# Sharing the weighting of gathered key/value rows between the Vector and Scalar engines, with the matching semaphores and step order

A Trainium2 kernel in raw Bass, reviewed for correctness before it was run.

## The reference

~~~python
import numpy as np
import jax
import jax.numpy as jnp
def _softmax(x, axis=-1):
    return jax.nn.softmax(x, axis=axis)
def _gelu(x):
    return jax.nn.gelu(x, approximate=True)
def _silu(x):
    return jax.nn.silu(x)
def _sigmoid(x):
    return jax.nn.sigmoid(x)
def _layernorm(x, axis=-1, eps=1e-05):
    m = jnp.mean(x, axis=axis, keepdims=True)
    v = jnp.var(x, axis=axis, keepdims=True)
    return (x - m) / jnp.sqrt(v + eps)
def _scatter_add(tgt, idx, src, axis=0):
    return tgt.at[idx].add(src)
def _segment_sum(src, seg, n):
    return jax.ops.segment_sum(src, seg, n)
kernel_name = 'mk_vit_tower_cls_d1_tok_img256_r4_6ada4c'
def setup_inputs(seed: int=0):
    np.random.seed(seed)
    _w = jnp.asarray
    def _rec_inputs():
        import jax
        import jax.numpy as jnp
        _rk = jax.random.key(seed)
        x = -0.000596345 + 1.00056 * jax.random.normal(jax.random.fold_in(_rk, 1), (128, 64, 64, 3), jnp.float32)
        cls_tok = 0.02 * jax.random.normal(jax.random.fold_in(_rk, 5), (1, 1, 64), jnp.float32)
        return (x, cls_tok)
    x, cls_tok = _rec_inputs()
    def _L0_tok_setup():
        import jax, jax.numpy as jnp
        import numpy as np
        from jax import lax
        NEG_SLOPE = 0.01
        def leaky(v):
            return jnp.where(v >= 0, v, NEG_SLOPE * v)
        key = jax.random.key(seed)
        ks = jax.random.split(key, 12)
        B, H, W = (16, 64, 64)
        width, mx, my, L, nl = (32, 16, 16, 3, 4)
        scale = 1.0 / (width * width)
        return {'x': jax.random.normal(ks[0], (B, H, W, 3), jnp.float32), 'input_grid': jax.random.uniform(ks[1], (H, W, 2), jnp.float32), 'P_w': jax.random.normal(ks[2], (5, width), jnp.float32) * 0.3, 'P_b': jax.random.normal(ks[3], (width,), jnp.float32) * 0.05, 'spec_wr': jax.random.uniform(ks[4], (nl, width, width, mx, my), jnp.float32) * scale, 'spec_wi': jax.random.uniform(ks[5], (nl, width, width, mx, my), jnp.float32) * scale, 'conv_w': jax.random.normal(ks[6], (nl, width, width, L, L), jnp.float32) * 0.05, 'conv_b': jax.random.normal(ks[7], (nl, width), jnp.float32) * 0.05, 'Q1_w': jax.random.normal(ks[8], (width, width), jnp.float32) * 0.15, 'Q1_b': jax.random.normal(ks[9], (width,), jnp.float32) * 0.05, 'Q2_w': jax.random.normal(ks[10], (width, 1), jnp.float32) * 0.15, 'Q2_b': jax.random.normal(ks[11], (1,), jnp.float32) * 0.05}
    _L0_tok_all = _L0_tok_setup()
    _L0_tok_in = {k: v for k, v in _L0_tok_all.items() if k in ('input_grid', 'P_w', 'P_b', 'spec_wr', 'spec_wi', 'conv_w', 'conv_b', 'Q1_w', 'Q1_b', 'Q2_w', 'Q2_b')}
    del _L0_tok_all
    def _L0_attn_setup():
        import jax, jax.numpy as jnp
        import numpy as np
        import math
        NUM_HEADS = 8
        HEAD_SIZE = 32
        def get_alibi_slopes(n_heads):
            def pow2_slopes(n):
                start = 2.0 ** (-2.0 ** (-(math.log2(n) - 3)))
                ratio = start
                return [start * ratio ** i for i in range(n)]
            if math.log2(n_heads).is_integer():
                return np.array(pow2_slopes(n_heads), dtype=np.float32)
            cp2 = 2 ** math.floor(math.log2(n_heads))
            extra = pow2_slopes(2 * cp2)[0::2][:n_heads - cp2]
            return np.array(pow2_slopes(cp2) + extra, dtype=np.float32)
        ALIBI_SLOPES = jnp.asarray(get_alibi_slopes(NUM_HEADS))
        key = jax.random.key(seed)
        ks = jax.random.split(key, 6)
        B, T, C = (32, 128, 64)
        s = 1.0 / math.sqrt(C)
        return {'x': jax.random.normal(ks[0], (B, T, C), dtype=jnp.float32), 'Wq': jax.random.normal(ks[1], (C, NUM_HEADS * HEAD_SIZE), dtype=jnp.float32) * s, 'Wk': jax.random.normal(ks[2], (C, NUM_HEADS * HEAD_SIZE), dtype=jnp.float32) * s, 'Wv': jax.random.normal(ks[3], (C, NUM_HEADS * HEAD_SIZE), dtype=jnp.float32) * s, 'Wo': jax.random.normal(ks[4], (NUM_HEADS * HEAD_SIZE, C), dtype=jnp.float32) * s, 'bo': jax.random.normal(ks[5], (C,), dtype=jnp.float32) * 0.01}
    _L0_attn_all = _L0_attn_setup()
    _L0_attn_in = {k: v for k, v in _L0_attn_all.items() if k in ('Wq', 'Wk', 'Wv', 'Wo', 'bo')}
    del _L0_attn_all
    def _L0_ffn_setup():
        import jax, jax.numpy as jnp
        import numpy as np
        DIM = 64
        HEADS = 8
        NUM_KEYS = 64
        NUM_KV = NUM_KEYS ** 2
        PK_TOPK = 16
        FINAL_TOPK = 16
        DIM_KEY = DIM // 2
        P = 2
        def _pk(x, Wq_pk, pk_keys):
            b, n, _ = x.shape
            q = (x @ Wq_pk).reshape(b, n, P, HEADS, DIM_KEY).transpose(2, 0, 1, 3, 4)
            sim = jnp.einsum('pbnhd,pkhd->pbnhk', q, pk_keys)
            scores, idx = jax.lax.top_k(sim, PK_TOPK)
            idx0 = idx[0]
            idx1 = idx[1] * NUM_KEYS
            index = (idx0[..., :, None] + idx1[..., None, :]).reshape(b, n, HEADS, PK_TOPK * PK_TOPK)
            score = (scores[0][..., :, None] + scores[1][..., None, :]).reshape(b, n, HEADS, PK_TOPK * PK_TOPK)
            final_scores, pk_idx = jax.lax.top_k(score, FINAL_TOPK)
            final_indices = jnp.take_along_axis(index, pk_idx, axis=-1)
            final_scores = jax.nn.softmax(final_scores, axis=-1)
            return (final_scores, final_indices)
        key = jax.random.key(seed)
        ks = jax.random.split(key, 7)
        b, n = (2, 256)
        std = 0.02
        x = jax.random.normal(ks[0], (b, n, DIM), dtype=jnp.float32)
        Wq_pk = jax.random.normal(ks[1], (DIM, P * HEADS * DIM_KEY), dtype=jnp.float32) * std
        pk_keys = jax.random.normal(ks[2], (P, NUM_KEYS, HEADS, DIM_KEY), dtype=jnp.float32) * std
        Wq = jax.random.normal(ks[3], (DIM, HEADS * DIM), dtype=jnp.float32) * std
        keys_table = jax.random.normal(ks[4], (NUM_KV * HEADS, DIM), dtype=jnp.float32) * std
        values_table = jax.random.normal(ks[5], (NUM_KV * HEADS, DIM), dtype=jnp.float32) * std
        Wo = jax.random.normal(ks[6], (DIM * HEADS, DIM), dtype=jnp.float32) * std
        return {'x': x, 'Wq_pk': Wq_pk, 'pk_keys': pk_keys, 'Wq': Wq, 'keys_table': keys_table, 'values_table': values_table, 'Wo': Wo}
    _L0_ffn_all = _L0_ffn_setup()
    _L0_ffn_in = {k: v for k, v in _L0_ffn_all.items() if k in ('Wq_pk', 'pk_keys', 'Wq', 'keys_table', 'values_table', 'Wo')}
    del _L0_ffn_all
    return {'x': x, 'cls_tok': cls_tok, 'L0_tok_input_grid': _L0_tok_in['input_grid'], 'L0_tok_P_w': _L0_tok_in['P_w'], 'L0_tok_P_b': _L0_tok_in['P_b'], 'L0_tok_spec_wr': _L0_tok_in['spec_wr'], 'L0_tok_spec_wi': _L0_tok_in['spec_wi'], 'L0_tok_conv_w': _L0_tok_in['conv_w'], 'L0_tok_conv_b': _L0_tok_in['conv_b'], 'L0_tok_Q1_w': _L0_tok_in['Q1_w'], 'L0_tok_Q1_b': _L0_tok_in['Q1_b'], 'L0_tok_Q2_w': _L0_tok_in['Q2_w'], 'L0_tok_Q2_b': _L0_tok_in['Q2_b'], 'L0_attn_Wq': _L0_attn_in['Wq'], 'L0_attn_Wk': _L0_attn_in['Wk'], 'L0_attn_Wv': _L0_attn_in['Wv'], 'L0_attn_Wo': _L0_attn_in['Wo'], 'L0_attn_bo': _L0_attn_in['bo'], 'L0_ffn_Wq_pk': _L0_ffn_in['Wq_pk'], 'L0_ffn_pk_keys': _L0_ffn_in['pk_keys'], 'L0_ffn_Wq': _L0_ffn_in['Wq'], 'L0_ffn_keys_table': _L0_ffn_in['keys_table'], 'L0_ffn_values_table': _L0_ffn_in['values_table'], 'L0_ffn_Wo': _L0_ffn_in['Wo']}
def reference(x, cls_tok, L0_tok_input_grid, L0_tok_P_w, L0_tok_P_b, L0_tok_spec_wr, L0_tok_spec_wi, L0_tok_conv_w, L0_tok_conv_b, L0_tok_Q1_w, L0_tok_Q1_b, L0_tok_Q2_w, L0_tok_Q2_b, L0_attn_Wq, L0_attn_Wk, L0_attn_Wv, L0_attn_Wo, L0_attn_bo, L0_ffn_Wq_pk, L0_ffn_pk_keys, L0_ffn_Wq, L0_ffn_keys_table, L0_ffn_values_table, L0_ffn_Wo):
    import jax
    import jax.numpy as jnp
    def _L0_tok_ref(x, input_grid, P_w, P_b, spec_wr, spec_wi, conv_w, conv_b, Q1_w, Q1_b, Q2_w, Q2_b):
        import jax, jax.numpy as jnp
        import numpy as np
        from jax import lax
        NEG_SLOPE = 0.01
        def leaky(v):
            return jnp.where(v >= 0, v, NEG_SLOPE * v)
        B, H, W, _ = x.shape
        nl, _, _, mx, my = spec_wr.shape
        grid = jnp.broadcast_to(input_grid[None], (B, H, W, input_grid.shape[-1]))
        h = jnp.concatenate([grid, x], axis=-1) @ P_w + P_b
        h = jnp.transpose(h, (0, 3, 1, 2))
        dn = ('NCHW', 'OIHW', 'NCHW')
        for i in range(nl):
            h_ft = jnp.fft.rfft2(h)
            w_c = spec_wr[i] + 1j * spec_wi[i]
            out_modes = jnp.einsum('bixy,ioxy->boxy', h_ft[:, :, :mx, :my], w_c)
            spec = jnp.fft.irfft2(out_modes, s=(H, W))
            conv = lax.conv_general_dilated(h, conv_w[i], (1, 1), 'SAME', dimension_numbers=dn)
            conv = conv + conv_b[i][None, :, None, None]
            h = leaky(spec + conv)
        h = jnp.transpose(h, (0, 2, 3, 1))
        h = leaky(h @ Q1_w + Q1_b)
        out = (h @ Q2_w + Q2_b)[..., 0]
        return out
    def _L0_attn_ref(x, Wq, Wk, Wv, Wo, bo):
        import jax, jax.numpy as jnp
        import numpy as np
        import math
        NUM_HEADS = 8
        HEAD_SIZE = 32
        def get_alibi_slopes(n_heads):
            def pow2_slopes(n):
                start = 2.0 ** (-2.0 ** (-(math.log2(n) - 3)))
                ratio = start
                return [start * ratio ** i for i in range(n)]
            if math.log2(n_heads).is_integer():
                return np.array(pow2_slopes(n_heads), dtype=np.float32)
            cp2 = 2 ** math.floor(math.log2(n_heads))
            extra = pow2_slopes(2 * cp2)[0::2][:n_heads - cp2]
            return np.array(pow2_slopes(cp2) + extra, dtype=np.float32)
        ALIBI_SLOPES = jnp.asarray(get_alibi_slopes(NUM_HEADS))
        B, T, C = x.shape
        H, D = (NUM_HEADS, HEAD_SIZE)
        q = (x @ Wq).reshape(B, T, H, D).transpose(0, 2, 1, 3)
        k = (x @ Wk).reshape(B, T, H, D).transpose(0, 2, 1, 3)
        v = (x @ Wv).reshape(B, T, H, D).transpose(0, 2, 1, 3)
        scale = 1.0 / math.sqrt(D)
        wei = jnp.einsum('bhtd,bhsd->bhts', q, k) * scale
        pos = jnp.arange(T)
        rel = (pos[None, :] - pos[:, None]).astype(jnp.float32)
        bias = ALIBI_SLOPES[:, None, None] * rel[None, :, :]
        wei = wei + bias[None]
        causal = pos[None, :] <= pos[:, None]
        wei = jnp.where(causal[None, None], wei, -jnp.inf)
        wei = jax.nn.softmax(wei, axis=-1)
        out = jnp.einsum('bhts,bhsd->bhtd', wei, v)
        out = out.transpose(0, 2, 1, 3).reshape(B, T, H * D)
        return out @ Wo + bo
    def _L0_ffn_ref(x, Wq_pk, pk_keys, Wq, keys_table, values_table, Wo):
        import jax, jax.numpy as jnp
        import numpy as np
        DIM = 64
        HEADS = 8
        NUM_KEYS = 64
        NUM_KV = NUM_KEYS ** 2
        PK_TOPK = 16
        FINAL_TOPK = 16
        DIM_KEY = DIM // 2
        P = 2
        def _pk(x, Wq_pk, pk_keys):
            b, n, _ = x.shape
            q = (x @ Wq_pk).reshape(b, n, P, HEADS, DIM_KEY).transpose(2, 0, 1, 3, 4)
            sim = jnp.einsum('pbnhd,pkhd->pbnhk', q, pk_keys)
            scores, idx = jax.lax.top_k(sim, PK_TOPK)
            idx0 = idx[0]
            idx1 = idx[1] * NUM_KEYS
            index = (idx0[..., :, None] + idx1[..., None, :]).reshape(b, n, HEADS, PK_TOPK * PK_TOPK)
            score = (scores[0][..., :, None] + scores[1][..., None, :]).reshape(b, n, HEADS, PK_TOPK * PK_TOPK)
            final_scores, pk_idx = jax.lax.top_k(score, FINAL_TOPK)
            final_indices = jnp.take_along_axis(index, pk_idx, axis=-1)
            final_scores = jax.nn.softmax(final_scores, axis=-1)
            return (final_scores, final_indices)
        b, n, d = x.shape
        q = (x @ Wq).reshape(b, n, HEADS, DIM) * DIM ** (-0.5)
        kv_scores, indices = _pk(x, Wq_pk, pk_keys)
        offsets = jnp.arange(HEADS, dtype=indices.dtype) * NUM_KV
        ind = indices + offsets[None, None, :, None]
        k = jnp.einsum('bnhk,bnhkd->bnhd', kv_scores, keys_table[ind])
        v = jnp.einsum('bnhk,bnhkd->bnhd', kv_scores, values_table[ind])
        sim = jnp.einsum('bihd,bjhd->bhij', q, k)
        neg = -jnp.finfo(sim.dtype).max
        causal = jnp.tril(jnp.ones((n, n), dtype=bool))
        sim = jnp.where(causal, sim, neg)
        attn = jax.nn.softmax(sim, axis=-1)
        out = jnp.einsum('bhij,bjhd->bhid', attn, v)
        out = out.transpose(0, 2, 1, 3).reshape(b, n, HEADS * DIM)
        return out @ Wo
    h = _L0_tok_ref(x, L0_tok_input_grid, L0_tok_P_w, L0_tok_P_b, L0_tok_spec_wr, L0_tok_spec_wi, L0_tok_conv_w, L0_tok_conv_b, L0_tok_Q1_w, L0_tok_Q1_b, L0_tok_Q2_w, L0_tok_Q2_b)
    h = jnp.concatenate([jnp.broadcast_to(cls_tok, (h.shape[0], 1, h.shape[2])), h], axis=1)
    h = h + _L0_attn_ref(_layernorm(h, axis=-1), L0_attn_Wq, L0_attn_Wk, L0_attn_Wv, L0_attn_Wo, L0_attn_bo)
    h = h + _L0_ffn_ref(_layernorm(h, axis=-1), L0_ffn_Wq_pk, L0_ffn_pk_keys, L0_ffn_Wq, L0_ffn_keys_table, L0_ffn_values_table, L0_ffn_Wo)
    return h
_drawn_inputs = setup_inputs
def setup_inputs(seed=0):
    import zlib
    import numpy as np
    out = dict(_drawn_inputs(seed))
    spreads = {}
    factors = {'L0_tok_spec_wr': 8.0,
     'L0_tok_spec_wi': 8.0,
     'L0_attn_bo': 4.445,
     'L0_ffn_Wq_pk': 8.0,
     'L0_ffn_pk_keys': 8.0,
     'L0_ffn_Wq': 64.0,
     'L0_ffn_keys_table': 64.0,
     'L0_ffn_values_table': 8.0,
     'L0_ffn_Wo': 8.0}
    for name, (base, spread) in spreads.items():
        noise = np.random.default_rng([zlib.crc32(name.encode()), seed]).standard_normal(out[name].shape)
        drawn = base * np.exp(spread * noise) if base else spread * noise
        out[name] = jnp.asarray(drawn.astype(out[name].dtype))
    for name, factor in factors.items():
        out[name] = (out[name] * factor).astype(out[name].dtype)
    return out
~~~

## The kernel before

This version passed the check below.

Parts that the change does not touch are left out, as marked.

~~~python
from contextlib import ExitStack
import numpy as np
import concourse.bass as bass
from concourse import mybir
F32 = mybir.dt.float32
U32 = mybir.dt.uint32
ALU = mybir.AluOpType
ACT = mybir.ActivationFunctionType
AX = mybir.AxisListType
IMGS = 128
SIDE = 64
CH = 32
LAYERS = 4
MODES = 16
GROUP = 8
GROUPS = IMGS // GROUP
PAIRS = GROUP // 2
STAGES = LAYERS + 1
UNITS = STAGES * GROUP
BLK = SIDE // 2
PITCH = BLK + 1
HA_LEN = BLK * PITCH
OFF_LEN = PITCH * PITCH + 1
HM = 128
WCH = 16
NWCH = HM // WCH
WRING = 4
H = 8
D1 = 32
D2 = 64
KEYS = 64
TOP = 16
ROWS = H * KEYS * KEYS
SPAN = 10
HALF = TOP // 2
GRING = 3
EPS = 1e-5
SLOPE = 0.01
NEG = -1e30
LOW = -3e38
CAND = [(0, 1, 16), (1, 1, 8), (2, 1, 5), (3, 1, 4), (4, 1, 3), (5, 3, 2), (8, 8, 1)]
NCAND = sum(n * b for _, n, b in CAND)
R_LN1, R_XT1, R_QKV, R_SC1, R_PT1, R_PV1, R_AOT, R_WO1, R_XT2, R_QPK = range(10)
R_SIM, R_TOP0, R_TOP1, R_CAND, R_SOFT = range(10, 15)
R_DEC = {15: (0, 2), 16: (2, 5), 17: (5, 8)}
R_SUM = {18: (0, 2), 19: (2, 5), 20: (5, 7), 21: (7, 9), 22: (9, 11), 24: (11, 14), 25: (14, 15), 26: (15, 16)}
R_KT, R_SC2, R_PT2, R_PV2, R_FOT, R_WO2, R_OUT = range(27, 34)
def tower_kernel(nc, x12, grid8, pw, pb, wl, cwt, cb, q1w, q1b, q2w, q2b, cls, wq, wk, wv, wo,
# ... lines 49 to 51 left out
    with ctx:
        def sb(name, shape, dt=F32):
            return ctx.enter_context(nc.sbuf_tensor(name, shape, dt))
        def pb_(name):
            return ctx.enter_context(nc.psum_tensor(name, [128, 512], F32))
        def sem(name):
            return ctx.enter_context(nc.semaphore(name))
        wmix = nc.dram_tensor("wmix", (LAYERS, 128, HM * 2 * CH), F32, kind="Internal").ap()
        turned = nc.dram_tensor("turned", (HM, 2 * GROUP, 2 * CH), F32, kind="Internal").ap()
        rows = nc.dram_tensor("rows", (IMGS * SIDE, SIDE), F32, kind="Internal").ap()
# ... lines 62 to 112 left out
        crest = rest[:, :, 0:NCAND]
        pwt = sb("pwt", [128, 2, H, TOP])
        psm = sb("psm", [128, 2, H])
        fx = tf[:, 0, :, :]
        ix = sb("ix", [128, 2, H, TOP], U32)
        gg = sb("gg", [128, GRING, HALF, 128])
        kv = sb("kv", [128, 2, H, D2])
        kvh = sb("kvh", [128, 2, D2])
# ... lines 121 to 143 left out
        wide = ctx.enter_context(nc.psum_tensor("wide", [128, 1024], F32))
# ... lines 145 to 149 left out
        s_fst, s_fold = sem("fold_y_done"), sem("fold_ready")
        s_off = [sem(f"offset_ready{i}") for i in range(GROUP)]
        s_tr, s_tt = sem("transposed"), sem("transposed_ready")
        s_fft, s_za, s_zd = sem("modes_done"), sem("modes_ready_even"), sem("modes_ready_odd")
        s_w = [sem(f"weights_in{i}") for i in range(WRING)]
        s_wchunk, s_mx = sem("weights_used"), sem("mixed_ready")
        s_mw = sem("mixed_out")
        s_mt, s_v, s_vt, s_vs = (sem("mode_rows_in"), sem("inv_y_done"), sem("inv_y_odd_ready"),
                                 sem("inv_y_ready"))
        s_q1, s_ql, s_qh, s_q2, s_rr, s_rows = (sem("hidden_done"), sem("hidden_biased"), sem("hidden_ready"), sem("head_done"),
                                          sem("rows_ready"), sem("rows_out"))
        s_ht = [sem(f"tokens_in{i}") for i in range(PAIRS)]
        s_ln, s_sd, s_xn, s_xtp, s_xt = (sem("ln_steps"), sem("std_ready"), sem("normed"), sem("normed_t_done"),
                                         sem("normed_t_ready"))
        s_qkp, s_qka, s_qkd = sem("qkv_done"), sem("qk_ready"), sem("v_ready")
        s_scp, s_sm1, s_ex1, s_ptp, s_pt = (sem("scores1_done"), sem("softmax1_steps"), sem("exp1_ready"),
                                            sem("probs1_t_done"), sem("probs1_t_ready"))
        s_pvp, s_ao, s_aop, s_aot, s_wop, s_h1 = (sem("pv1_done"), sem("attn1_steps"), sem("attn1_t_done"),
                                                  sem("attn1_t_ready"), sem("wo1_done"), sem("h1_steps"))
        s_qpp, s_qp, s_fq, s_smp, s_sim = (sem("qpk_done"), sem("qpk_ready"), sem("fq_ready"), sem("sim_done"),
                                           sem("sim_ready"))
        s_top, s_cst, s_pws, s_pwe, s_dst = (sem("top_steps"), sem("cand_steps"), sem("weight_steps"),
                                             sem("weight_exp"), sem("decode_steps"))
        s_g = [sem(f"gathered{i}") for i in range(2 * H)]
        s_mul, s_red, s_kv = sem("rows_weighted"), sem("rows_summed"), sem("kv_ready")
        s_vf, s_ktp, s_kt = sem("values_ready"), sem("keys_t_done"), sem("keys_t_ready")
        s_sc2, s_sm2, s_ex2, s_pt2p, s_pt2 = (sem("scores2_done"), sem("softmax2_steps"), sem("exp2_ready"),
                                              sem("probs2_t_done"), sem("probs2_t_ready"))
        s_pv2, s_fo, s_fop, s_fot, s_wo2, s_ob = (sem("pv2_done"), sem("attn2_steps"), sem("attn2_t_done"),
                                                  sem("attn2_t_ready"), sem("wo2_done"), sem("rows_final"))
        s_out = [sem("out_even"), sem("out_odd")]
        n_const = [0]
        s_met = {k: sem(f"wait_met_{k}") for k in ("pe", "dve", "pool")}
        def held(engine, name):
            engine.sem_inc(s_met[name], 1)
        U2 = 2 * UNITS
        A2 = 2 * LAYERS * GROUP
        FOLDS = LAYERS * GROUP
        QUADS = LAYERS * 2
        MB = NWCH // 2
        CHUNKS = LAYERS * NWCH
        PI = LAYERS * PAIRS
        LN, SM, TOPS, CS, PW, DEC = 6, 6, 8, 8, 4, 27
        def static(it):
            return isinstance(it, int)
        def tile_no(it, j):
            return 0 if static(it) and it == 0 else PAIRS * it + (j - PAIRS + 1)
        def steps(u, fno):
            s, i = divmod(u, GROUP)
            if not fno:
                return [u], []
# ... lines 201 to 203 left out
            return [step], [step + 1] if i == GROUP - 1 and s < LAYERS else []
        def tiles(it, now, tail):
            for j, step in [(j, step) for step in now for j in range(-3, PAIRS)]:
                r = step - SPAN * j
                if not 0 <= r <= R_OUT:
                    continue
                if static(it) and (it == 0 and j != 0 or it == 1 and j < 0) or tail and j >= 0:
                    continue
                yield j, r, static(it) and it == 0
        def older(it, j, k):
            return tile_no(it, j) - k >= 1 if static(it) else True
        def younger(it, j, k):
            return it > 0 and tile_no(it, j) + k <= IMGS // 2 if static(it) else True
        def iterations(engine, body):
            body(0, UNITS, True, False)
            body(1, UNITS, True, False)
            with engine.Fori(2, GROUPS) as it:
                body(it, UNITS, True, False)
            body(GROUPS, UNITS, False, False)
            body(GROUPS + 1, R_OUT - SPAN + 1, False, True)
        def image_ready(engine, it, u):
            if u < GROUP:
# ... lines 226 to 232 left out
        def _(sp):
# ... lines 234 to 236 left out
            def col(v):
                return v.rearrange("(a b) -> a b", b=1)
            def row(v, n):
                return v.rearrange("(a b) -> a b", a=1).to_broadcast([128, n])
            sp.wait_ge(s_zero, 1)
            stage = tt[:, :, :, :, :].rearrange("k a b i c -> k (a b i c)")
# ... lines 243 to 324 left out
            def tile_out(it, j, is_cls):
                m = tile_no(it, j)
                sp.wait_ge(s_ob, m + 1)
                for e in range(2):
                    if is_cls:
                        half = slice(IMGS // 2 * e, IMGS // 2 * (e + 1))
                        sp.dma_start(out[half, 0, :], ob[half, 0, :]).then_inc(s_out[e], 16)
                    else:
                        sp.dma_start(out[2 * (m - 1) + e, 1:SIDE + 1, :],
                                     ob[64 * e:64 * e + 64, j % 2, :]).then_inc(s_out[j % 2], 16)
            def body(it, units, fno, tail):
                if fno:
                    if not first(it):
# ... lines 338 to 380 left out
        def _(pool):
# ... lines 382 to 385 left out
            def gathers(it, j):
                m = tile_no(it, j)
                for q in range(2 * H):
# ... lines 389 to 393 left out
                    if not (first(it) and q < GRING):
                        pool.wait_ge(s_red, 2 * H * m + (q - GRING + 1 if q >= GRING else -((2 * H - 1 - q) % GRING)))
                    held(pool, "pool")
                    for k in range(HALF):
                        at = HALF * half + k
                        pool.indirect_dma_start(
                            out=gg[:, q % GRING, k, :], out_offset=None, in_=table,
                            in_offset=bass.IndirectOffsetOnAxis(ap=ix[:, j % 2, h, at:at + 1], axis=0),
                        ).then_inc(s_g[q], 16)
            gathers(0, 0)
            with pool.Fori(1, GROUPS + 1) as it:
# ... lines 405 to 407 left out
        def _(pe):
# ... lines 409 to 421 left out
            def conv_begin(it, u, hb):
# ... lines 423 to 425 left out
                if s == 0:
# ... lines 427 to 429 left out
                    mm(cvb[hb][:, :], lw[0:20, :], xl[0:20, i % 2, 512 * hb:512 * hb + 512], start=True,
                       stop=True).then_inc(s_conv, 1)
                    return
                if hb == 0:
# ... lines 434 to 507 left out
            def hidden(it, i, hb):
# ... lines 509 to 514 left out
                rhs = ha[:, i % 2, 16 * hb * PITCH:16 * (hb + 1) * PITCH].rearrange("k (y x) -> k y x", x=PITCH)[:, :, 0:BLK]
                mm(tpb[:, :].rearrange("k (y x) -> k y x", x=BLK), q1[:, :], rhs, start=True, stop=True).then_inc(s_q1, 1)
            def scalars(it, i, hb):
                pe.wait_ge(s_qh, 2 * GROUP * it + 2 * i + hb + 1)
                mm(tpb[0:34, :], q2[:, :], qh[:, 512 * hb:512 * hb + 512], start=True, stop=True).then_inc(s_q2, 1)
            def unit(it, u):
                s, i = divmod(u, GROUP)
# ... lines 522 to 551 left out
            def unit_end(it, u):
# ... lines 553 to 559 left out
                if i == GROUP - 1 and s == LAYERS:
                    for hb in range(2):
                        hidden(it, i, hb)
                        scalars(it, i, hb)
            def tile(it, j, r, is_cls):
                m = tile_no(it, j)
                n = m - 1
# ... lines 567 to 581 left out
                elif r == R_QKV:
# ... lines 583 to 585 left out
                    for c in range(2):
                        for w in range(2):
                            mm(wide[:, 256 * w + 128 * c:256 * w + 128 * c + 128], wqs[:, w, 128 * c:128 * c + 128],
                               xnt[:, :], start=True, stop=True)
                    mm(wide[:, 512:768], xnt[:, :], wqs[:, 2, :], start=True, stop=True).then_inc(s_qkp, 1)
                elif r == R_SC1 and not is_cls:
                    pe.wait_ge(s_qka, m + 1)
# ... lines 593 to 643 left out
                elif r == R_KT:
                    pe.wait_ge(s_kv, H * m + H)
                    if young(2):
                        pe.wait_ge(s_aot, m + 3)
# ... lines 648 to 679 left out
                elif r == R_WO2:
# ... lines 681 to 685 left out
                    last.then_inc(s_wo2, 1)
            def body(it, units, fno, tail):
                for u in range(units):
                    now, later = steps(u, fno)
# ... lines 690 to 699 left out
        def _(act):
            fn = nc.scalar.activation
            stage = tt[:, :, :, :, :].rearrange("k a b i c -> k (a b i c)")
            for c in range(4):
                act.wait_ge(s_wi, 16 * 4 * (c + 1))
                part = stage.rearrange("k (m r c) -> k m r c", r=2, c=CH)[:, :, 0, :]
                fn(part, part, ACT.Copy, scale=-1.0).then_inc(s_neg, 1)
            act.wait_ge(s_const, 16 * n_const[0])
            act.wait_ge(s_ws, 16 * (16 + 2 * LAYERS))
# ... lines 709 to 721 left out
            def turned(it, u, hb):
# ... lines 723 to 730 left out
                dst = tt[:, 4 * hb:4 * hb + 4, :, i % 4, :].rearrange("k a b c -> k (a b) c")
                fn(dst, tpb[:, :].rearrange("k (a c) -> k a c", c=CH), ACT.Copy).then_inc(s_tt, 1)
            def modes(it, s, q):
                act.wait_ge(s_fft, QUADS * it + 2 * s + q + 1)
# ... lines 735 to 740 left out
            def mixed(it, s, b):
                act.wait_ge(s_wchunk, CHUNKS * it + NWCH * (s - 1) + 2 * (b + 1))
                fn(mo[:, 512 * b:512 * b + 512], (b3, b4)[b % 2][:, :], ACT.Copy).then_inc(s_mx, 1)
            def inv_y(it, s, k):
                g = 8 * (s - 1) + k
                act.wait_ge(s_v, 2 * PI * it + g + 1)
                if g or not first(it):
                    act.wait_ge(s_vs, 2 * PI * it + g)
                fn(vt[:, :, :, :].rearrange("k b i c -> k (b i c)"), (b4, b3)[k % 2][:, 256:512], ACT.Copy).then_inc(s_vt, 1)
            def hidden(it, i, hb):
                g = 2 * GROUP * it + 2 * i + hb
# ... lines 752 to 754 left out
                if i:
                    act.wait_ge(s_q2, g - 1)
                fn(qh[:, 512 * hb:512 * hb + 512], tpb[:, :], ACT.Identity, bias=bias[:, 5:6]).then_inc(s_ql, 1)
            def token_rows(it, i, hb):
                act.wait_ge(s_q2, 2 * GROUP * it + 2 * i + hb + 1)
# ... lines 760 to 792 left out
            def unit_end(it, u):
# ... lines 794 to 800 left out
                if i == GROUP - 1 and s == LAYERS:
                    for hb in range(2):
                        hidden(it, i, hb)
                        token_rows(it, i, hb)
            def copies(dst, src, done, scale=1.0):
                fn(dst, src, ACT.Copy, scale=scale).then_inc(done, 1)
            def tile_middle(it, j, r, is_cls):
                m = tile_no(it, j)
                n = m - 1
                if r in (R_XT1, R_XT2):
                    k = int(r == R_XT2)
                    act.wait_ge(s_ln, LN * m + 3 * k + 2)
                    fn(lnst[:, k, 8:9], lnst[:, k, 7:8], ACT.Sqrt, bias=bias[:, 7:8]).then_inc(s_sd, 1)
                elif r in (R_PT1, R_PT2) and not is_cls:
                    one = r == R_PT1
                    act.wait_ge(s_sm1 if one else s_sm2, SM * n + 3)
                    fn(ee[:, :, :].rearrange("t h s -> t (h s)"), ee[:, :, :].rearrange("t h s -> t (h s)"), ACT.Exp)\
                        .then_inc(s_ex1 if one else s_ex2, 1)
                elif r == R_SOFT:
                    act.wait_ge(s_pws, PW * m + 1)
                    w = pwt[:, j % 2, :, :].rearrange("t h k -> t (h k)")
                    fn(w, w, ACT.Exp).then_inc(s_pwe, 1)
            def tile(it, j, r, is_cls):
                m = tile_no(it, j)
# ... lines 825 to 835 left out
                elif r == R_QKV:
                    act.wait_ge(s_qkp, m + 1)
                    src = wide[:, 256:512].rearrange("k (c t) -> k c t", c=2)
                    if is_cls:
                        for a in range(4):
                            last = fn(k0b[32 * a:32 * a + 32, :, a], src[32 * a:32 * a + 32, :, 0], ACT.Copy)
                    else:
                        if old(1):
                            act.wait_ge(s_scp, n)
                        fn(qt[:, :, :].rearrange("k c t -> k (c t)"), wide[:, 0:256], ACT.Copy, scale=float(D1) ** -0.5)
                        for a in range(4):
                            last = fn(kb[32 * a:32 * a + 32, :, a, :], src[32 * a:32 * a + 32, :, :], ACT.Copy)
                    last.then_inc(s_qka, 1)
                elif r in (R_PT1, R_PT2) and not is_cls:
# ... lines 850 to 855 left out
                    for c in range(2):
                        last = fn(pt[:, 4 * c:4 * c + 4, :].rearrange("s h t -> s (h t)"), wide[:, 512 * c:512 * c + 512], ACT.Copy)
                    last.then_inc(s_pt if one else s_pt2, 1)
                elif r == R_AOT:
                    act.wait_ge(s_aop, m + 1)
                    if old(3):
                        act.wait_ge(s_wo2, m - 2)
                    copies(aot[:, 0:2, :].rearrange("k c t -> k (c t)"), b5[:, 0:256], s_aot)
                elif r == R_QPK:
                    act.wait_ge(s_qpp, m + 1)
                    if old(2):
                        act.wait_ge(s_sc2, n - 1)
                    copies(qk[:, :, :].rearrange("k c t -> k (c t)"), wide[:, 0:512], s_qp)
                    copies(fq[:, j % 2, :, :].rearrange("k c t -> k (c t)"), wide[:, 512:1024], s_fq, float(D2) ** -0.5)
                elif r == R_SIM:
                    act.wait_ge(s_smp, m + 1)
                    if not is_cls:
                        act.wait_ge(s_dst, DEC * m)
                    if old(2):
                        act.wait_ge(s_pt2p, n - 1)
                        act.wait_ge(s_sm2, SM * (n - 2) + 6)
                    for c in range(2):
                        last = fn(sim[:, 8 * c:8 * c + 8, :].rearrange("t g k -> t (g k)"), wide[:, 512 * c:512 * c + 512], ACT.Copy)
                    last.then_inc(s_sim, 1)
                elif r == R_KT:
                    act.wait_ge(s_ktp, m + 1)
                    if is_cls:
                        for e in range(2):
                            last = fn(kcb[64 * e:64 * e + 64, :, e], b5[64 * e:64 * e + 64, :]
                                      .rearrange("k (c t) -> k c t", c=4)[:, :, 0], ACT.Copy)
                        last.then_inc(s_kt, 1)
                    else:
                        if young(1):
                            act.wait_ge(s_smp, m + 2)
                        copies(qk[:, :, :].rearrange("k c t -> k (c t)"), b5[:, :], s_kt)
                elif r == R_FOT:
                    act.wait_ge(s_fop, m + 1)
                    if young(2):
                        act.wait_ge(s_wop, m + 3)
                    copies(aot[:, :, :].rearrange("k c t -> k (c t)"), b5[:, :], s_fot)
            def body(it, units, fno, tail):
                def middle(now):
                    for j, r, is_cls in tiles(it, now, tail):
                        tile_middle(it, j, r, is_cls)
                for u in range(units):
                    now, later = steps(u, fno)
                    if fno:
                        unit(it, u, lambda: middle(now))
                    else:
                        middle(now)
                    for j, r, is_cls in tiles(it, now, tail):
                        tile(it, j, r, is_cls)
                    if fno:
                        unit_end(it, u)
                    middle(later)
                    for j, r, is_cls in tiles(it, later, tail):
                        tile(it, j, r, is_cls)
            iterations(act, body)
        @block.vector
        def _(dve):
            v = nc.vector
            dve.wait_ge(s_const, 16 * n_const[0])
            def inv_y(it, s, g):
                dve.wait_ge(s_vt, 2 * PI * it + 8 * (s - 1) + g + 1)
                k, c = divmod(g, 4)
                even = (b4, b3)[c % 2][:, 0:256].rearrange("k (b i c) -> k b i c", b=2, i=4)
                for low, op in ((0, ALU.add), (4, ALU.subtract)):
                    last = v.tensor_tensor(vs[:, k, :, low + c, :, :].rearrange("k i b c -> k b i c"), even, vt[:, :, :, :], op)
                last.then_inc(s_vs, 1)
            def folds(it, u):
                image_ready(dve, it, u)
                if u == 0 and not first(it):
                    dve.wait_ge(s_q2, 2 * GROUP * it)
                img = ha[:, u % 2, :].rearrange("k (y x) -> k y x", x=PITCH)
                base = 3 * FOLDS * it + 3 * u
                if u or not first(it):
                    dve.wait_ge(s_fold, FOLDS * it + u)
                for p, op in ((0, ALU.add), (1, ALU.subtract)):
                    if p:
                        dve.wait_ge(s_fst, base + 2)
                    v.tensor_tensor(fold1[:, :, :], img[:, 0:16, 0:BLK], img[:, 16:32, 0:BLK], op).then_inc(s_fst, 1)
# ... lines 937 to 952 left out
            def rectified(it, u, hb):
                dve.wait_ge(s_lin, U2 * it + 2 * u + hb + 1)
                img = ha[:, u % 2, 16 * hb * PITCH:16 * (hb + 1) * PITCH].rearrange("k (y x) -> k y x", x=PITCH)[:, :, 0:BLK]
                v.scalar_tensor_tensor(img, img, SLOPE, img, ALU.mult, ALU.max).then_inc(s_act, 1)
            def hidden(it, i, hb):
                dve.wait_ge(s_ql, 2 * GROUP * it + 2 * i + hb + 1)
                part = qh[:, 512 * hb:512 * hb + 512]
                v.scalar_tensor_tensor(part, part, SLOPE, part, ALU.mult, ALU.max).then_inc(s_qh, 1)
            def unit(it, u, middle):
                s, i = divmod(u, GROUP)
                if s >= 1 and i == 0:
                    for g in range(4):
# ... lines 965 to 998 left out
            def normed(m, k, src, is_cls):
# ... lines 1000 to 1002 left out
                if k or not is_cls:
                    dve.wait_ge(s_xtp, 2 * m + k)
                v.tensor_scalar(xn[:, :], src, lnst[:, k, 6:7], lnst[:, k, 9:10], ALU.subtract, ALU.mult).then_inc(s_xn, 1)
            def shares(a, n, ex, steps):
                dve.wait_ge(ex, n + 1)
# ... lines 1008 to 1010 left out
                dve.wait_ge(steps, SM * n + 5)
                v.tensor_tensor(smx[:, a, 3, :], ee[:, :, 128], smx[:, a, 2, :], ALU.mult).then_inc(steps, 1)
            def shift(it, a, n, steps):
                if not (static(it) and n == 0):
# ... lines 1015 to 1025 left out
            def tile(it, j, r, is_cls):
# ... lines 1027 to 1037 left out
                elif r == R_SC1 and not is_cls:
                    dve.wait_ge(s_scp, n + 1)
                    dve.wait_ge(s_top, TOPS * m)
                    for h in range(H):
                        v.scalar_tensor_tensor(ee[:, h, 0:128], rel[:, :], 0.5 ** (h + 1), wide[:, 128 * h:128 * h + 128],
                                               ALU.mult, ALU.add)
                    v.tensor_tensor(ee[:, :, 128], b5[:, 0:H], relcls[:, :], ALU.add).then_inc(s_sm1, 1)
                    shift(it, 0, n, s_sm1)
                elif r == R_PT1 and not is_cls:
                    shares(0, n, s_ex1, s_sm1)
                elif r == R_PV1 and not is_cls:
# ... lines 1049 to 1052 left out
                    if old(3):
                        dve.wait_ge(s_fo, 2 * n - 4)
                    v.tensor_tensor(atmp, v0[:, :, :], smx[:, 0, 3, :].unsqueeze(2).to_broadcast(wide1), ALU.mult).then_inc(s_ao, 1)
                    if old(3):
                        dve.wait_ge(s_fop, m - 2)
                    v.tensor_tensor(ao, b5[:, 0:256].rearrange("t (h d) -> t h d", h=H),
                                    smx[:, 0, 2, :].unsqueeze(2).to_broadcast(wide1), ALU.mult).then_inc(s_ao, 1)
                    dve.wait_ge(s_ao, 3 * n + 2)
                    v.tensor_tensor(ao, ao, atmp, ALU.add).then_inc(s_ao, 1)
# ... lines 1062 to 1087 left out
                    dve.wait_ge(s_top, base + 1)
                    held(dve, "dve")
                    for h in range(H):
                        v.max_index(ti[:, p, h, 0:8], tv[:, p, h, 0:8], sim[:, H * p + h, :])
                        last = v.match_replace(rest[:, h, :], tv[:, p, h, 0:8], sim[:, H * p + h, :], LOW)
                    last.then_inc(s_top, 1)
                    dve.wait_ge(s_top, base + 2)
                    held(dve, "dve")
                    for h in range(H):
                        last = v.max(tv[:, p, h, 8:16], rest[:, h, :])
                    last.then_inc(s_top, 1)
                    dve.wait_ge(s_top, base + 3)
                    held(dve, "dve")
                    for h in range(H):
                        last = v.max_index(ti[:, p, h, 8:16], tv[:, p, h, 8:16], rest[:, h, :])
                    last.then_inc(s_top, 1)
                elif r == R_CAND:
                    base = CS * m
                    dve.wait_ge(s_top, TOPS * m + 8)
                    if not is_cls:
                        dve.wait_ge(s_dst, DEC * m)
                        dve.wait_ge(s_pws, PW * m)
                        dve.wait_ge(s_aop, m + 1)
                        if not (static(it) and m < 2):
                            dve.wait_ge(s_mul, 2 * H * (m - 1))
                    v.tensor_tensor(tf[:, 0, :, :], ti[:, 0, :, :], headoff[:, :].unsqueeze(2).to_broadcast([128, H, TOP]), ALU.add)
                    v.tensor_scalar(tf[:, 1, :, :], ti[:, 1, :, :], float(KEYS), None, ALU.mult).then_inc(s_cst, 1)
                    dve.wait_ge(s_cst, base + 1)
                    if old(2):
                        dve.wait_ge(s_fop, m - 1)
                    at = 0
                    for a, na, nb in CAND:
                        for dst, src in ((cs, tv), (ci_, tf)):
                            last = v.tensor_tensor(
                                dst[:, :, at:at + na * nb].rearrange("t h (a b) -> t h a b", b=nb),
                                src[:, 0, :, a:a + na].unsqueeze(3).to_broadcast([128, H, na, nb]),
                                src[:, 1, :, 0:nb].unsqueeze(2).to_broadcast([128, H, na, nb]), ALU.add)
                        at += na * nb
                    last.then_inc(s_cst, 1)
                    dve.wait_ge(s_cst, base + 2)
                    held(dve, "dve")
                    for h in range(H):
                        last = v.max(fv[:, h, 0:8], cs[:, h, :])
                    last.then_inc(s_cst, 1)
                    dve.wait_ge(s_cst, base + 3)
                    held(dve, "dve")
                    for h in range(H):
                        v.max_index(fp[:, h, 0:8], fv[:, h, 0:8], cs[:, h, :])
                        last = v.match_replace(crest[:, h, :], fv[:, h, 0:8], cs[:, h, :], LOW)
# ... lines 1137 to 1142 left out
                    dve.wait_ge(s_cst, base + 5)
                    v.tensor_tensor(pwt[:, j % 2, :, :], fv[:, :, :], fv[:, :, 0:1].to_broadcast([128, H, TOP]),
                                    ALU.subtract).then_inc(s_pws, 1)
                    for h in range(H):
                        last = v.max_index(fp[:, h, 8:16], fv[:, h, 8:16], crest[:, h, :])
                    last.then_inc(s_cst, 3)
                elif r == R_SOFT:
                    dve.wait_ge(s_pwe, m + 1)
                    w = pwt[:, j % 2, :, :]
                    v.tensor_reduce(psm[:, 0, :], w, AX.X, ALU.add).then_inc(s_pws, 1)
                    dve.wait_ge(s_pws, PW * m + 2)
                    v.reciprocal(psm[:, 1, :], psm[:, 0, :]).then_inc(s_pws, 1)
                    dve.wait_ge(s_pws, PW * m + 3)
                    v.tensor_tensor(w, w, psm[:, 1, :].unsqueeze(2).to_broadcast([128, H, TOP]), ALU.mult).then_inc(s_pws, 1)
                elif r in R_DEC:
                    group = list(R_DEC).index(r)
# ... lines 1159 to 1162 left out
                            dve.wait_ge(s_ptp, n + 2)
                            dve.wait_ge(s_sm1, SM * n + 12)
                    for h in range(h0, h1_):
                        base = DEC * m + 3 * h + group
                        full = [128, TOP, NCAND]
                        if not (first(it) and h == 0):
                            dve.wait_ge(s_dst, base)
                        v.tensor_tensor(hot, fp[:, h, :].unsqueeze(2).to_broadcast(full), iota[:, :].unsqueeze(1).to_broadcast(full),
                                        ALU.is_equal).then_inc(s_dst, 1)
                        dve.wait_ge(s_dst, base + 1)
                        v.tensor_tensor(hot, hot, ci_[:, h, :].unsqueeze(1).to_broadcast(full), ALU.mult).then_inc(s_dst, 1)
                        dve.wait_ge(s_dst, base + 2)
                        v.tensor_reduce(fx[:, h, :], hot, AX.X, ALU.add).then_inc(s_dst, 1)
                    dve.wait_ge(s_dst, DEC * m + 3 * h1_ + group)
                    v.tensor_copy(ix[:, j % 2, h0:h1_, :], fx[:, h0:h1_, :]).then_inc(s_dst, 1)
                elif r in R_SUM:
                    for q in range(*R_SUM[r]):
                        h, half = divmod(q, 2)
                        if q == 0:
                            dve.wait_ge(s_pws, PW * m + 4)
                            if not is_cls:
                                dve.wait_ge(s_ktp, m)
                                dve.wait_ge(s_vf, m)
                        slot = q % GRING
                        dve.wait_ge(s_g[q], 16 * HALF * (m + 1))
                        rows8 = gg[:, slot, :, :]
                        v.tensor_tensor(rows8, rows8, pwt[:, j % 2, h, HALF * half:HALF * half + HALF].unsqueeze(2)
                                        .to_broadcast([128, HALF, 128]), ALU.mult).then_inc(s_mul, 1)
                        dve.wait_ge(s_mul, 2 * H * m + q + 1)
                        if half and not (first(it) and h == 0):
                            dve.wait_ge(s_kv, H * m + h)
                        v.tensor_reduce(kvh[:, :, :] if half else kv[:, :, h, :],
                                        rows8.rearrange("t k (w d) -> t w d k", w=2), AX.X, ALU.add)\
                            .then_inc(s_red, 1)
                        if half:
                            dve.wait_ge(s_red, 2 * H * m + q + 1)
                            v.tensor_tensor(kv[:, :, h, :], kv[:, :, h, :], kvh[:, :, :], ALU.add).then_inc(s_kv, 1)
                elif r == R_KT:
                    dve.wait_ge(s_kv, H * m + H)
                    if old(1):
                        dve.wait_ge(s_pv2, n)
                    v.tensor_copy((vc if is_cls else vf)[:, :, :], kv[:, 1, :, :]).then_inc(s_vf, 1)
                elif r == R_SC2 and not is_cls:
                    dve.wait_ge(s_sc2, n + 1)
                    dve.wait_ge(s_dst, DEC * m + DEC * (2 if young(1) else 1))
                    for e in range(2):
                        v.tensor_tensor(ee[:, :, 0:128].rearrange("t (c e) s -> t c e s", e=2)[:, :, e, :],
                                        wide[:, 512 * e:512 * e + 512].rearrange("t (c s) -> t c s", c=4),
                                        mask[:, :].unsqueeze(1).to_broadcast([128, 4, 128]), ALU.add)
                    v.tensor_copy(ee[:, :, 128], b5[:, 0:H]).then_inc(s_sm2, 1)
                    shift(it, 1, n, s_sm2)
                elif r == R_PT2 and not is_cls:
                    shares(1, n, s_ex2, s_sm2)
                elif r == R_PV2 and not is_cls:
# ... lines 1217 to 1221 left out
                    if young(2):
                        dve.wait_ge(s_ao, 3 * n + 9)
                    v.tensor_tensor(ftmp[:, :, :], vc[:, :, :], smx[:, 1, 3, :].unsqueeze(2).to_broadcast(full), ALU.mult)
                    if young(2):
                        dve.wait_ge(s_aop, m + 3)
                    v.tensor_tensor(fo[:, :, :], b5[:, :].rearrange("t (h d) -> t h d", h=H),
                                    smx[:, 1, 2, :].unsqueeze(2).to_broadcast(full), ALU.mult).then_inc(s_fo, 1)
                    dve.wait_ge(s_fo, 2 * n + 1)
                    v.tensor_tensor(fo[:, :, :], fo[:, :, :], ftmp[:, :, :], ALU.add).then_inc(s_fo, 1)
                elif r == R_WO2:
# ... lines 1232 to 1235 left out
                    v.tensor_tensor(ob[:, j % 2, :], h1[:, j % PAIRS, :], b5[:, 0:SIDE], ALU.add).then_inc(s_ob, 1)
            def body(it, units, fno, tail):
                def middle(now):
                    for j, r, is_cls in tiles(it, now, tail):
                        tile_middle(it, j, r, is_cls)
                def late(now):
                    for bulk in (False, True):
                        for j, r, is_cls in tiles(it, now, tail):
                            if (r in R_DEC or r in R_SUM) == bulk:
                                tile(it, j, r, is_cls)
                for u in range(units):
                    now, later = steps(u, fno)
                    if fno:
                        unit(it, u, lambda: middle(now))
                    else:
                        middle(now)
                    late(now)
                    if fno:
                        unit_end(it, u)
                    middle(later)
                    late(later)
            iterations(dve, body)
def constants():
# ... lines 1259 to 1299 left out
    cst = {"ft_c": ft, "i1_c": i1, "i2_c": i2, "ident_c": np.eye(128), "rel_c": rel, "relcls_c": relcls,
           "iota_c": np.tile(np.arange(NCAND), (128, 1)), "head_c": np.tile(np.arange(H) * KEYS * KEYS, (128, 1))}
# ... lines 1302 to 1306 left out
def kernel(**inputs):
# ... lines 1308 to 1327 left out
    for name, a in arrays.items():
        a = np.ascontiguousarray(a)
        maps[f"in_{name}"] = a
        args[name] = nc.dram_tensor(f"in_{name}", a.shape, mybir.dt.from_np(a.dtype), kind="ExternalInput").ap()
    args["out"] = nc.dram_tensor("out_tokens", (IMGS, SIDE + 1, SIDE), F32, kind="ExternalOutput").ap()
# ... lines 1333 to 1336 left out
~~~

## The change

The Vector engine used to multiply every gathered block of key/value rows by its softmax weights before reducing it. The change gives the odd blocks (the second eight picks of each head) to the Scalar engine, which scales each row in place by a per-partition weight. The Vector engine keeps the even blocks and all the reductions. A new semaphore `s_amul` hands each scaled block over, `s_mul` now counts only even blocks, and the Scalar engine runs this work last in each step so that other tile work is not held up.

~~~diff
--- before.py
+++ after.py
@@ -170,9 +170,10 @@
                                            sem("sim_ready"))
         s_top, s_cst, s_pws, s_pwe, s_dst = (sem("top_steps"), sem("cand_steps"), sem("weight_steps"),
                                              sem("weight_exp"), sem("decode_steps"))
         s_g = [sem(f"gathered{i}") for i in range(2 * H)]
-        s_mul, s_red, s_kv = sem("rows_weighted"), sem("rows_summed"), sem("kv_ready")
+        s_amul = sem("odd_rows_weighted")
+        s_mul, s_red, s_kv = sem("even_rows_weighted"), sem("rows_summed"), sem("kv_ready")
         s_vf, s_ktp, s_kt = sem("values_ready"), sem("keys_t_done"), sem("keys_t_ready")
         s_sc2, s_sm2, s_ex2, s_pt2p, s_pt2 = (sem("scores2_done"), sem("softmax2_steps"), sem("exp2_ready"),
                                               sem("probs2_t_done"), sem("probs2_t_ready"))
         s_pv2, s_fo, s_fop, s_fot, s_wo2, s_ob = (sem("pv2_done"), sem("attn2_steps"), sem("attn2_t_done"),
@@ -876,8 +877,19 @@
                         act.wait_ge(s_sm2, SM * (n - 2) + 6)
                     for c in range(2):
                         last = fn(sim[:, 8 * c:8 * c + 8, :].rearrange("t g k -> t (g k)"), wide[:, 512 * c:512 * c + 512], ACT.Copy)
                     last.then_inc(s_sim, 1)
+                elif r in R_SUM:
+                    for h, half in [divmod(q, 2) for q in range(*R_SUM[r])]:
+                        if half:
+                            q = 2 * h + half
+                            if h == 0:
+                                act.wait_ge(s_pws, PW * m + 4)
+                            act.wait_ge(s_g[q], 16 * HALF * (m + 1))
+                            for k in range(HALF):
+                                row = gg[:, q % GRING, k, :]
+                                last = fn(row, row, ACT.Copy, scale=pwt[:, j % 2, h, HALF + k:HALF + k + 1])
+                            last.then_inc(s_amul, 1)
                 elif r == R_KT:
                     act.wait_ge(s_ktp, m + 1)
                     if is_cls:
                         for e in range(2):
@@ -896,21 +908,24 @@
             def body(it, units, fno, tail):
                 def middle(now):
                     for j, r, is_cls in tiles(it, now, tail):
                         tile_middle(it, j, r, is_cls)
+                def late(now):
+                    for bulk in (False, True):
+                        for j, r, is_cls in tiles(it, now, tail):
+                            if (r in R_SUM) == bulk:
+                                tile(it, j, r, is_cls)
                 for u in range(units):
                     now, later = steps(u, fno)
                     if fno:
                         unit(it, u, lambda: middle(now))
                     else:
                         middle(now)
-                    for j, r, is_cls in tiles(it, now, tail):
-                        tile(it, j, r, is_cls)
+                    late(now)
                     if fno:
                         unit_end(it, u)
                     middle(later)
-                    for j, r, is_cls in tiles(it, later, tail):
-                        tile(it, j, r, is_cls)
+                    late(later)
             iterations(act, body)
         @block.vector
         def _(dve):
             v = nc.vector
@@ -1108,9 +1123,10 @@
                         dve.wait_ge(s_dst, DEC * m)
                         dve.wait_ge(s_pws, PW * m)
                         dve.wait_ge(s_aop, m + 1)
                         if not (static(it) and m < 2):
-                            dve.wait_ge(s_mul, 2 * H * (m - 1))
+                            dve.wait_ge(s_mul, H * (m - 1))
+                            dve.wait_ge(s_amul, H * (m - 1))
                     v.tensor_tensor(tf[:, 0, :, :], ti[:, 0, :, :], headoff[:, :].unsqueeze(2).to_broadcast([128, H, TOP]), ALU.add)
                     v.tensor_scalar(tf[:, 1, :, :], ti[:, 1, :, :], float(KEYS), None, ALU.mult).then_inc(s_cst, 1)
                     dve.wait_ge(s_cst, base + 1)
                     if old(2):
@@ -1183,13 +1199,16 @@
                             if not is_cls:
                                 dve.wait_ge(s_ktp, m)
                                 dve.wait_ge(s_vf, m)
                         slot = q % GRING
-                        dve.wait_ge(s_g[q], 16 * HALF * (m + 1))
                         rows8 = gg[:, slot, :, :]
-                        v.tensor_tensor(rows8, rows8, pwt[:, j % 2, h, HALF * half:HALF * half + HALF].unsqueeze(2)
-                                        .to_broadcast([128, HALF, 128]), ALU.mult).then_inc(s_mul, 1)
-                        dve.wait_ge(s_mul, 2 * H * m + q + 1)
+                        if half:
+                            dve.wait_ge(s_amul, H * m + h + 1)
+                        else:
+                            dve.wait_ge(s_g[q], 16 * HALF * (m + 1))
+                            v.tensor_tensor(rows8, rows8, pwt[:, j % 2, h, 0:HALF].unsqueeze(2)
+                                            .to_broadcast([128, HALF, 128]), ALU.mult).then_inc(s_mul, 1)
+                            dve.wait_ge(s_mul, H * m + h + 1)
                         if half and not (first(it) and h == 0):
                             dve.wait_ge(s_kv, H * m + h)
                         v.tensor_reduce(kvh[:, :, :] if half else kv[:, :, h, :],
                                         rows8.rearrange("t k (w d) -> t w d k", w=2), AX.X, ALU.add)\
~~~

## The check

The check is the build for the chip, then a run in the instruction-level simulator with its race detector on. The run must end, and the outputs must be finite and agree with the reference within bounds. The ways it can end:

A. it passes
B. a data race: two accesses to the same memory (SBUF, PSUM or DRAM) that nothing orders, a PSUM bank conflict among them
C. a semaphore race: a wait that different increments can meet, or an increment or clear that is not ordered with a wait and can change what the wait sees
D. deadlock or hang: instructions wait on each other for ever, whether the build finds the cycle, the simulator stops, or the run times out
E. NaN or inf turns up in an output or on the way
F. wrong values: finite, but they differ from the reference by more than the check allows
G. a read of memory that was never written or still holds another tile's data, or an access out of bounds
H. the build refuses the kernel: no space, an operand or instruction that the hardware rules do not allow, or a check of the builder such as low-precision accumulation
I. the chip stops the program with an error

## The review, before the run

**Ring buffer `gg`.** The gather DMAs write a slot, and the Scalar engine now rewrites odd blocks after `act.wait_ge(s_g[q], 16 * HALF * (m + 1))`. That is 128 per tile, exactly eight DMAs of 16.
- Only the last of the eight copies increments `s_amul`. The passing version already relies on in-order completion this way, for example with the two copies of `R_PT1`.
- The Vector reduce waits on `s_amul`, then increments `s_red`. The Pool engine waits on `s_red` before refilling the slot. The chain DMA, Scalar, Vector, Pool is closed, though the Vector engine now sees odd gathers only through the Scalar engine.
- The same chain orders a later overwrite of `ix` after the odd gathers that read it.

**Counts.** The odd blocks over the `R_SUM` ranges are 1 in step 18, 3 in 19, 5 in 20, 7 in 21, 9 in 22, 11 and 13 in 24, none in 25, and 15 in 26. That makes eight, so `s_amul` grows by `H` per tile and `H * m + h + 1` is right. The even blocks also number eight, so `s_mul` at `H * m + h + 1` is right. The `R_CAND` waits become `H * (m - 1)` on each semaphore, which is all of tile m-2. No other wait on `s_mul` is visible.

**Weights `pwt`.** The Scalar engine reads them after `s_pws >= PW * m + 4`, the increment of the normalising multiply. The wait stands at `h == 0`, whose block 1 comes first.
- Tiles 0 and 1 both have `j == 0`, so they share a half, and the `R_CAND` wait is skipped for `m < 2`.
- The overwrite is still ordered. While reducing tile 0 the Vector engine already waited for `s_amul` to reach 8, so all Scalar reads of that half are done.

**Deadlock.** This is the largest risk, since the Vector bulk work now waits on the Scalar engine and the Scalar engine waits on gathers that need Vector reduces.
- Gather q needs reduce q-3. No range exceeds three blocks, so reduce q-3 lies in an earlier step: block 13 in step 24 needs reduce 10, from step 22. Block 1 in step 18 sits behind gather 0, which needs the previous tile's reduce 15. That reduce ran when this tile was at step 16.
- At most one tile is in `R_SUM` per step, because neighbouring tiles are ten steps apart and the range spans nine.
- Within a step, Scalar non-sum work may wait on Vector non-bulk work. The Vector `late` runs non-bulk first, so this cannot loop through a reduce. The Scalar `late` also puts sums last.
- At layer boundaries `late(later)` follows `unit_end`. At step 8 the Vector `R_XT2` already needed the square root from Scalar `middle(later)`. So Scalar `unit_end` could not already depend on the Vector work that follows.
- `R_SIM` waits for `s_dst` of the previous tile, ten steps older and already decoded.

The least trusted place is this new edge from Vector bulk work to the whole Scalar `unit` of the same step, because parts of `unit` are not shown. PE tile work, which Vector non-bulk work already needs, also follows the PE `unit`. A dependency on Vector `unit_end` is therefore unlikely.

**Operands.** The scale is a `[128, 1]` fp32 slice, `pwt[:, j % 2, h, HALF + k:HALF + k + 1]`. The Trainium skill's page "ScalarE: Activation LUTs" allows scale as a per-partition pointer. Copy is listed there as a filler function in every table set. Bias stays at its default. The in-place form is already used for the `part` negation. Input and output are both `[128, 128]`.

**Numerics.** One fp32 multiply by the same weight, so values match the earlier product. The reduction order is unchanged.

**Other checks.** About 103 semaphores are visible, so one more should fit. `r in R_SUM` (18 to 26) collides with no visible Scalar branch. `kv` and `kvh` keep their waits. No PSUM bank is touched. The tail and first iterations use the same `tiles` generator on both engines.

Chances: A 86%, B 3%, C 2%, D 5%, E 0.5%, F 1%, G 0.5%, H 1.5%, I 0.5%.

Forecast: A

## The result

The version passed the check.

## Which parts matter

Each of these was run through the same check:

- the change without its part at lines 880 to 880 (from `elif r == R_KT:`) of the kernel before: deadlocked ("DeadlockException: Deadlock detected! / simulate(): machine quiescent with 20 timeline(s) still parked — deadlock: /   core 0 I-16443: parked on SemWait { wait: SyncWait { sync_type: semaphore, id: 121, ant_name: Some("transposed"), wait_mode: sem_ge_imm, wait_value: Some(43), wait_reg: None }, receive_overhead_ns: 8 }")
- the change without its part at lines 1112 to 1191 (from `dve.wait_ge(s_mul, 2 * H * (m - 1))`) of the kernel before: failed with a data race ("RaceCondition: Single-core race (core 0) / READ(gg) without proper synchronization with prior op WRITE(gg) which is Activation instruction #157, but this READ is only synchronized with Activation instructions through #155. / Prior Instruction I-16420 : ACT Activation wait:S[gathered1]>=128 out=[dt.float32@gg_set+1024:[[3072, 128], [1, 128]]] in=[dt.float32@gg_set+1024:[[3072, 128], [1, 128]], 0, dt.float32@pwt_set+8:[[256, 128], [1, 1]], 0] func=ActivationFunctionType.Copy ")

## Why

The change moves one writer of `gg` to another engine, so the outcome depends on the handover at each odd block. The two runs with a part left out test its two halves.

**Scalar to Vector on `gg`.** The Scalar engine scales eight rows in place, and only the last copy carries `last.then_inc(s_amul, 1)`. The Vector engine waits with `dve.wait_ge(s_amul, H * m + h + 1)` before its `tensor_reduce`.

With the Vector part left out, the old multiply and its `s_g[q]` wait come back, and the run failed with a race on `gg`. The printed prior write is `gg_set+1024` with `S[gathered1]>=128` and scale `pwt_set+8`. A slot holds 8 × 128 = 1024 elements, 128 is 16 × 8 × (0 + 1), and offset 8 is head 0, pick 8. So it is row 0 of block 1, tile 0. A wait on the gather alone says nothing about a second writer that waits on the same gather. In that version the odd rows would also be weighted twice, but the race came first.

**The increment must exist once per odd block.** With the Scalar `R_SUM` branch left out, the run deadlocked. In code order, tile 0 reaches `R_SUM` 18 with blocks 0 and 1. Block 0 passes on `s_mul`. Block 1 waits for `s_amul` ≥ 1, and its only increment is in the missing branch. Reduce 1 then never happens, and Pool's gather 4 needs `s_red` ≥ 4 − 3 + 1 = 2.

The tool prints a wait on `transposed`, one of 20 parked timelines. That wait looks like a consequence of the stop, but the message does not name the first blocked wait.

**Counts.** The ranges of `R_SUM` hold blocks 0 to 15 once each, so eight even and eight odd per tile. `s_mul` and `s_amul` each grow by `H` per tile, which matches `H * m + h + 1` and the two `H * (m - 1)` waits in `R_CAND`. Had `2 * H * (m - 1)` stayed on the halved `s_mul`, it would ask tile 2 for 16 where tiles 0 and 1 together give 16, tile 3 for 32, its own even blocks included, and later tiles for ever more of the younger tiles' work (not run).

**Refilling a slot.** Pool waits on `s_red`. For an odd block the Vector reduce that raises it comes after the `s_amul` wait, so the Scalar reads and writes are finished before the next gather lands.

**Circular waiting.** One new cycle would need the Scalar engine to wait for a gather that depends on a reduce further on in the Vector stream. No range exceeds three blocks and `GRING` is 3, so the reduce that gather q needs, q − 3, is always in an earlier step. For example, block 13 in step 24 needs reduce 10 of step 22. Block 1 sits behind gather 0, which needs the previous tile's reduce 15, done in that tile's `R_SUM` 26, when this tile is at step 16. With four blocks in one step on a ring of three, this argument would no longer hold (not run). Another cycle would need Scalar work ahead of the sums to wait for Vector work behind them; part of that work is not printed, and the pass is the evidence against it.

**Weights.** `act.wait_ge(s_pws, PW * m + 4)` matches four increments per tile: one in `R_CAND` and three in `R_SOFT`. The overwrite of a `pwt` half comes after Vector's own `s_amul` waits for its last user. That includes tiles 0 and 1, which share half 0 because both have `j == 0` and skip the `s_mul` and `s_amul` waits in `R_CAND`.

**Not settled.** No run kept the Scalar engine's old single loop in place of `late`, so whether that reordering is needed for correctness or only for speed is open. The `R_CAND` waits were removed only together with the reduce-side waits, so their own need is not shown either.

## On a chip

The pass does not show that the split saves time on a chip. The skill page "ScalarE: Activation LUTs" gives a fixed cost per ACTIVATE and about 93 ns more for each pointer operand, and the code now issues eight 128-element ACTIVATEs per odd block where one Vector multiply stood. No chip run is shown.

## The review in hindsight

The review was right. It was decided by the closed chain "DMA, Scalar, Vector, Pool", by the count of eight odd blocks per tile, and by the check that reduce q-3 always lies in an earlier step. The two runs bear out the handover: without the Vector waits the same `gg` block races, and without the Scalar increments the machine stops.

One step was wrong. "At step 8 the Vector `R_XT2` already needed the square root from Scalar `middle(later)`" places a tile step at a layer boundary, but `steps`, part of which is not printed, puts only steps 4, 13, 22 and 31 in `later`, and at none of them is any tile at `R_XT2`. The pass supports the conclusion, not that particular argument. The review did name the new edge to the Scalar `unit` as its least trusted place and said that parts of it were unseen.

## What to carry to other kernels

When part of an in-place update moves to another engine, the next reader must wait on that engine's completion. A wait on the original load no longer orders anything against the new writer, as the race run shows. Recount every wait on a semaphore whose increments were split. Then check that everything the new engine waits for up to that completion depends only on work that stands before the new wait in the stream of the engine that now waits for it.
